# A change to a kernel

A Trainium2 kernel in raw Bass. Each change is traced through the code before it is run; then its result is given, and at the end why.

## The kernel

This version passes the check below. Parts that the changes do not touch are left out, as marked.

~~~python
from contextlib import ExitStack
import numpy as np
import concourse.bass as bass
from concourse import mybir
F32 = mybir.dt.float32
F32R = mybir.dt.float32r
I32 = mybir.dt.int32
U32 = mybir.dt.uint32
U8 = mybir.dt.uint8
U16 = mybir.dt.uint16
BF16 = mybir.dt.bfloat16
ALU = mybir.AluOpType
ACT = mybir.ActivationFunctionType
AX = mybir.AxisListType
P = 128
B, S, DM = 32, 256, 512
H, DH = 16, 32
KC = DM // P
HG = P // DH
BK = 64
# ... lines 21 to 26 left out
NE, DP = 8, 32
PB = P // B
NR = (S + NE * (PB - 1)) // PB
# ... lines 30 to 35 left out
def wait_alone(eng, sem, value, passed):
    wait(eng, sem, value)
    if not isinstance(value, int):
        eng.sem_inc(passed, 1)
def wait(eng, sem, value):
    if isinstance(value, int) and value <= 0:
        return
    eng.wait_ge(sem, value)
# ... lines 44 to 66 left out
        self.groups = B // nb
# ... lines 68 to 85 left out
        self.groups = B // self.nb
        self.tiles = self.groups * self.c
def kernel_program(nc, x, x_t, ctx_t, mask, pad, wq, wk, wv, wo, sigs_t, wf, bf, ident_d, choose_d, slots_d, place_d, pe_t, out):
    x1 = nc.dram_tensor("x1_scratch", (B * S, DM + 2), F32, kind="Internal").ap()
    top = ExitStack()
    with top:
        def sb(name, shape, dt=F32, stack=top):
            return stack.enter_context(nc.sbuf_tensor(name, shape, dt))
        def sem(name):
            return top.enter_context(nc.semaphore(name))
        pS = top.enter_context(nc.psum_tensor("pS", [P, 2, 2 * 512], F32))
        pT = top.enter_context(nc.psum_tensor("pT", [P, 2, 512], F32))
        pA = top.enter_context(nc.psum_tensor("pA", [P, 2, 512], F32))
        ident = sb("ident", [P, P])
        neg_half = sb("neg_half", [P, 1])
        gather_rows = sb("gather_rows", [P, NR], I32)
        scatter_rows = sb("scatter_rows", [P, NR], I32)
        expert_of = sb("expert_of", [1, NR], I32)
# ... lines 104 to 109 left out
        bias_all = sb("bias_all", [P, NE, DM])
# ... lines 111 to 145 left out
        SHORT = h = Short()
# ... lines 147 to 182 left out
        cnt_i = sb("cnt_i", [P, 2, NE], I32, prep)
        cnt = sb("cnt", [P, NE], F32, prep)
        cnt_upto = sb("cnt_upto", [P, NE, NE], F32, prep)
        starts = sb("starts", [P, NE], F32, prep)
        match = sb("match", [P, 2, 2, PB * NR], BF16, prep)
        rows_f = sb("rows_f", [P, 2, NR], F32, prep)
        expert_f = sb("expert_f", [1, NR, NE - 1], F32, prep)
        started = sb("started", [1, NR], F32, prep)
# ... lines 191 to 198 left out
        h.y_mom = sb("y_mom", [P, 2, 2], F32, st)
        st.close()
        c_before, c_expert, c_first, c_upto, c_batch, c_pos = columns(choose, CHOOSE)
# ... lines 202 to 225 stand in the diff
        ident_loaded = sem("ident_loaded")
        ones_set = sem("ones_set")
        half_set = sem("half_set")
# ... lines 229 to 236 left out
        bias_loaded = sem("bias_loaded")
# ... lines 238 to 246 left out
        x_loaded = [sem(f"x_loaded_{r}") for r in range(2 * SHORT.c)]
# ... lines 248 to 278 left out
        y_stored = [sem(f"y_stored_{b}") for b in range(2)]
# ... lines 280 to 318 left out
        def load_expert_set(sp, experts):
            for t in experts:
                load_expert(sp, t)
        def load_bias(sp):
            sp.dma_start(bias_all[:].rearrange("p t n -> p (t n)"),
                         bf.rearrange("(a t) n -> a (t n)", a=1).broadcast_to([P, NE * DM])).then_inc(bias_loaded, 16)
        def full_sync(sp, f):
            c = f.c
            def load_x(g, q):
# ... lines 328 to 331 left out
                sp.dma_start(f.x_sb[:, q, :], x[bass.ds(row, P), :]).then_inc(all_x_loaded[q], 16)
# ... lines 333 to 342 left out
            def load_mask(g):
                b0 = first_batch(g)
                wait_alone(sp, all_bias_ready, g * c, sync_passed)
                for n in range(f.nbk):
                    sp.dma_start(f.mask_u8[:, :, n, :],
                                 mask[f.first_block + n, :, bass.ds(b0, f.nb)].rearrange("p b q k -> p (b q) k"))\
                        .then_inc(all_mask_in, 16)
                sp.dma_start(f.pad_u8[:], pad[:, bass.ds(b0, f.nb)].rearrange("p b q -> p (b q)")).then_inc(all_mask_in, 16)
            def store_y(i, q):
                row = sp.snap(i * (c * P) + q * P) if not isinstance(i, int) else i * c * P + q * P
                sp.wait_ge(y_ready, i * c + q + 1)
                sp.dma_start(x1[bass.ds(row, P), :], f.y_sb[:, q % 2, :]).then_inc(y_stored[q % 2], 16)
# ... lines 355 to 363 left out
            with sp.Fori(1, f.groups) as i:
                group(i)
            sp.wait_ge(all_kt_done, f.groups * f.nt)
# ... lines 367 to 373 stand in the diff
            c = f.c
            def ctx_low(g):
                wait(pool, all_ctx_hi_ready, g + 1)
                pool.tensor_tensor(f.ctx_lo[:].rearrange("p c s k -> p s c k"), f.ctx_raw[:],
                                   f.ctx_hi[:].bitcast(F32).rearrange("p c s k -> p s c k"), ALU.subtract)\
                    .then_inc(all_ctx_lo_ready, 1)
            def rstd(g, q):
                n = g * c + q
                wait_alone(pool, all_mom_ready, n + 1, pool_passed)
                pool.tensor_scalar(f.rstd[:, q, 0:1], f.mom[:, q, 1:2], EPS, None, ALU.add).then_inc(all_var_ready, 1)
# ... lines 384 to 386 left out
                pool.tensor_scalar(f.rstd[:, q, 2:3], f.mom[:, q, 0:1], f.rstd[:, q, 1:2], -1.0,
                                   ALU.mult, ALU.mult).then_inc(all_shift_ready, 1)
            def y_rstd(i, q):
# ... lines 390 to 393 left out
                pool.tensor_scalar(f.y_mom[:, q % 2, 1:2], f.y_mom[:, q % 2, 1:2], EPS, None, ALU.add).then_inc(y_var_ready, 1)
                pool.wait_ge(y_var_ready, n + 1)
                pool.tensor_tensor(y[:, DM + 1:DM + 2], f.y_mom[:, q % 2, 1:2], neg_half[:], ALU.pow).then_inc(y_ready, 1)
            def mask_bias(g):
                wait_alone(pool, all_mask_in, 16 * (f.nbk + 1) * (g + 1), pool_passed)
                pool.tensor_scalar(f.pad_big[:], f.pad_u8[:], BIG, None, ALU.mult).then_inc(all_pad_ready, 1)
                wait(pool, all_s_drained, g * (c * f.nbk))
                wait_alone(pool, all_pad_ready, g + 1, pool_passed)
                for q in range(c):
                    pool.tensor_scalar(f.bias[:, q].rearrange("p n k -> p (n k)"),
                                       f.mask_u8[:, q].rearrange("p n k -> p (n k)"),
                                       f.pad_big[:, q:q + 1], -BIG, ALU.mult, ALU.add).then_inc(all_bias_ready, 1)
# ... lines 406 to 409 left out
                mask_bias(i)
                for q in range(c):
                    y_rstd(i, q)
# ... lines 413 to 420 stand in the diff
                act.wait_ge(all_ctx_loaded, 16 * f.slots * (g + 1))
                wait(act, all_v_done, f.nt * g)
                act.copy(f.ctx_hi[:].rearrange("p c s k -> p s c k"), f.ctx_raw[:]).then_inc(all_ctx_hi_ready, 1)
            def xt_high(g, q):
                act.wait_ge(all_xt_done, g * c + q + 1)
                act.copy(f.xt_hi[:, :, q * P:(q + 1) * P], pT[:, q % 2, :].rearrange("p (c n) -> p c n", c=KC))\
                    .then_inc(all_xt_hi_ready, 1)
            def k_copy(g, t):
                act.wait_ge(all_k_done, g * f.nt + t + 1)
                act.copy(f.k_sb[:], pA[:, a_banks("K0")[0], :]).then_inc(all_a_drained[a_banks("K0")[0]], 1)
            def kt_copy(g, t):
                if isinstance(g, int) and g == 0:
# ... lines 433 to 435 left out
                for h in range(HG):
                    r = slice(h * DH, (h + 1) * DH)
                    src = pA[r, b, :].rearrange("p (c s k) -> p c s k", c=KC, s=2)
                    for s in range(2):
                        ins = act.copy(f.kd[r, 2 * t + s, :, (h % 2) * BK:(h % 2 + 1) * BK], src[:, :, s, :])
                ins.then_inc(all_a_drained[b], 1)
            def v_copy(g):
                for t in range(f.nt):
                    act.wait_ge(all_v_done, g * f.nt + t + 1)
                    src = pA[:, a_banks("V0")[0], :].rearrange("p (r e c) -> p r e c", r=H // 2, e=2)
                    for s in range(2):
                        for e in range(2):
                            ins = act.copy(f.vd[e * BK:(e + 1) * BK, 2 * t + s, :, e * DH:(e + 1) * DH],
                                           src[s * BK:(s + 1) * BK, :, e, :])
                    ins.then_inc(all_a_drained[a_banks("V0")[0]], 1)
            def q_copy(g, m):
                act.wait_ge(all_q_done, g * KC + m + 1)
                b = a_banks(f"Q{m}")[0]
                act.copy(f.qt[:, m, :], pA[:, b, 0:c * P]).then_inc(all_a_drained[b], 1)
# ... lines 455 to 464 left out
            def normalise(g, q):
                n = g * c + q
                wait(act, all_shift_ready, n + 1)
                wait(act, all_xt_done, n + 1 - c)
                act.activation(f.xn[:, q, :], f.x_sb[:, q, :], ACT.Identity, bias=f.rstd[:, q, 2:3],
                               scale=f.rstd[:, q, 1:2]).then_inc(all_xn_ready, 1)
            def ot_high(i, q):
                act.wait_ge(all_ot_done, i * c + q + 1)
                wait(act, op_done, i * c + q)
                act.copy(f.ot_hi[:].rearrange("p c n -> p (c n)"), pT[:, q % 2, :]).then_inc(ot_hi_ready, 1)
            def group(i):
                ctx_high(i)
                for q in range(c):
                    normalise(i, q)
# ... lines 479 to 487 left out
                    exps(i, q)
                    pt_copy(i, q)
                    ot_high(i, q)
# ... lines 491 to 498 stand in the diff
            dve.memset(f.vd[:], 0.0).then_inc(all_zeroed, 1)
            def moments(g, q):
                n = g * c + q
# ... lines 502 to 506 left out
            def xt_low(g, q):
                dve.wait_ge(all_xt_hi_ready, g * c + q + 1)
                t = slice(q * P, (q + 1) * P)
                dve.tensor_tensor(f.xt_lo[:, :, t], pT[:, q % 2, :].rearrange("p (c n) -> p c n", c=KC),
                                  f.xt_hi[:, :, t].bitcast(F32), ALU.subtract).then_inc(all_t_drained[q % 2], 2)
            def mask_scores(i, q):
# ... lines 513 to 515 left out
                for k in range(f.nbk):
# ... lines 517 to 519 left out
                    dve.tensor_tensor(f.s_sb[:, k, :].rearrange("p (h k) -> p h k", h=H),
                                      pS[:, ring, :].rearrange("p (h k) -> p h k", h=H),
                                      f.bias[:, q, k:k + 1, :].broadcast_to([P, H, BK]), ALU.add).then_inc(all_s_drained, 1)
# ... lines 523 to 525 left out
            def shift_scores(i, q):
                dve.wait_ge(all_max_ready, i * c + q + 1)
                for k in range(f.nbk):
                    t = f.s_sb[:, k, :].rearrange("p (h k) -> p h k", h=H)
                    dve.scalar_tensor_tensor(t, f.row[:, q % 2, 0, :].unsqueeze(2).broadcast_to([P, H, BK]), FLOOR, t,
                                             ALU.max, ALU.subtract).then_inc(all_shifted, 1)
            def row_sums(i, q):
# ... lines 533 to 535 left out
                dve.tensor_reduce(f.row[:, q % 2, 1, :], t, AX.XY, ALU.add).then_inc(all_sum_ready, 1)
# ... lines 537 to 555 left out
            def residual(i, q):
                b, _ = f.output_read(i, q)
                dve.wait_ge(op_done, i * c + q + 1)
                wait(dve, y_stored[q % 2], 16 * (i * (c // 2) + q // 2))
                dve.tensor_tensor(f.y_sb[:, q % 2, 0:DM], pA[:, b, :], f.x_sb[:, q, :], ALU.add).then_inc(all_a_drained[b], 1)
# ... lines 561 to 578 left out
                    ot_low(i, q)
                    residual(i, q)
                    y_moments(i, q)
# ... lines 582 to 588 stand in the diff
                wait(pe, all_t_drained[b], f.t.before(i, name, b))
            def a_free(i, name):
                b = a_banks(name)[0]
# ... lines 592 to 596 left out
            def three(dst, lhs, rhs, k, last):
                for n, (a, b) in enumerate(((0, 0), (0, 1), (1, 0))):
                    mm = pe.matmul(dst, lhs[a], rhs[b], start=(k == 0 and n == 0), stop=(last and n == 2))
                return mm
            def transpose_x(i, q):
# ... lines 602 to 604 left out
                for k in range(KC):
                    mm = pe.transpose(pT[:, b, k * P:(k + 1) * P], f.xn[:, q, k * P:(k + 1) * P], ident[:])
# ... lines 607 to 710 left out
        def short_sync(sp, h):
# ... lines 712 to 728 left out
            def store_y(t):
                sp.wait_ge(y_ready, t + 1)
                sp.dma_start(x1[t * P:(t + 1) * P, :], h.y_sb[:, t % 2, :]).then_inc(y_stored[t % 2], 16)
# ... lines 732 to 749 left out
            def tiles():
# ... lines 751 to 756 left out
            def each_tile():
                for t in range(h.tiles):
                    g, q = divmod(t, h.c)
                    if q == 0 and g + 2 < h.groups:
                        load_ctx(g + 2)
                        load_xt(g + 2)
                    if q == 0 and g + 1 < h.groups:
                        load_mask(g + 1)
                    if 2 <= t and t + 6 < h.tiles:
                        load_x(t + 6)
                    if t >= 2:
                        store_y(t - 2)
                    if t == h.tiles - 5:
# ... lines 770 to 784 stand in the diff
        def short_gpsimd(pool, h):
            def ctx_low(g):
                pool.wait_ge(ctx_hi_ready, g + 1)
                pool.tensor_tensor(h.ctx_lo[:, g % 2].rearrange("p c s k -> p s c k"), h.ctx_raw[:],
                                   h.ctx_hi[:, g % 2].bitcast(F32).rearrange("p c s k -> p s c k"), ALU.subtract)\
                    .then_inc(ctx_lo_ready, 1)
            def xt_low(g):
                for k in range(KC):
                    pool.wait_ge(xt_hi_ready, KC * g + k + 1)
                    pool.tensor_tensor(h.xt_lo[:, k, :], h.xt_raw[:, k, :], h.xt_hi[:, k, :].bitcast(F32), ALU.subtract)\
                        .then_inc(xt_lo_ready, 1)
            def rstd(t):
# ... lines 797 to 799 left out
                pool.tensor_scalar(r[:, 0:1], h.mom[:, t % h.c, 1:2], EPS, None, ALU.add).then_inc(var_ready, 1)
# ... lines 801 to 803 left out
                pool.tensor_scalar(r[:, 2:3], r[:, 1:2], -SCALE, None, ALU.mult).then_inc(scale_ready, 1)
            def y_rstd(t):
# ... lines 806 to 808 left out
                pool.tensor_scalar(m[:, 1:2], m[:, 1:2], EPS, None, ALU.add).then_inc(y_var_ready, 1)
                pool.wait_ge(y_var_ready, t + 1)
                pool.tensor_tensor(y[:, DM + 1:DM + 2], m[:, 1:2], neg_half[:], ALU.pow).then_inc(y_ready, 1)
            def mask_bias(g):
                pool.wait_ge(mask_in, 32 * (g + 1))
                pool.tensor_scalar(h.pad_big[:], h.pad_u8[:], BIG, None, ALU.mult).then_inc(pad_ready, 1)
                wait(pool, s_drained, h.c * (g - 1))
                pool.wait_ge(pad_ready, g + 1)
                for q in range(h.c):
                    pool.tensor_scalar(h.bias[:, (h.c * g + q) % (2 * h.c), :], h.mask_u8[:, q, :],
                                       h.pad_big[:, q:q + 1], -BIG, ALU.mult, ALU.add).then_inc(bias_ready, 1)
# ... lines 820 to 837 left out
            def tiles():
                for t in range(h.tiles):
                    g, q = divmod(t, h.c)
                    if t >= 2:
                        y_rstd(t - 2)
                    if t + 2 < h.tiles:
                        rstd(t + 2)
                    if q == 1 and g + 1 < h.groups:
                        mask_bias(g + 1)
                    if t + 1 < h.tiles:
                        normalise_p(t + 1)
                    if q == 1 and g + 2 < h.groups:
# ... lines 850 to 857 stand in the diff
        def short_scalar(act, h):
            def bank(b):
                return pS[:, 1, b * 512:(b + 1) * 512]
            def ctx_high(g):
                act.wait_ge(ctx_loaded, 16 * h.nb * (g + 1))
                wait(act, v_done, g - 1)
                act.copy(h.ctx_hi[:, g % 2].rearrange("p c s k -> p s c k"), h.ctx_raw[:]).then_inc(ctx_hi_ready, 1)
            def xt_high(g):
                act.wait_ge(xt_loaded, 16 * (g + 1))
                wait(act, q_done, KC * g)
                for k in range(KC):
                    act.copy(h.xt_hi[:, k, :], h.xt_raw[:, k, :]).then_inc(xt_hi_ready, 1)
            def k_copy(g):
                act.wait_ge(k_done, g + 1)
                act.copy(h.k_sb[:], bank(0)).then_inc(q_drained[0], 1)
            def kt_copy(g):
# ... lines 874 to 876 left out
                for j in range(HG):
                    r = slice(j * DH, (j + 1) * DH)
                    src = pS[r, 1, 512:1024].rearrange("p (c s k) -> p c s k", c=KC, s=2)
                    for s in range(2):
                        ins = act.copy(h.kd[r, g % 2, s, :, (j % 2) * BK:(j % 2 + 1) * BK], src[:, :, s, :])
                ins.then_inc(q_drained[1], 1)
            def v_copy(g):
                act.wait_ge(v_done, g + 1)
                src = bank(1).rearrange("p (r e c) -> p r e c", r=H // 2, e=2)
                for s in range(2):
                    for e in range(2):
                        ins = act.copy(h.vd[e * BK:(e + 1) * BK, g % 2, s, :, e * DH:(e + 1) * DH],
                                       src[s * BK:(s + 1) * BK, :, e, :])
                ins.then_inc(q_drained[1], 1)
            def q_copy(g, m):
                act.wait_ge(q_done, KC * g + m + 1)
                act.copy(h.qt[:, g % 2, m, :], bank(m % 2)).then_inc(q_drained[m % 2], 1)
# ... lines 894 to 898 left out
            def pt_copy(t):
                for b in range(2):
                    act.wait_ge(pt_done, 2 * t + b + 1)
                    act.copy(h.pt[:, 4 * b:4 * b + 4, :].rearrange("p r n -> p (r n)"), pT[:, b, :]).then_inc(p_copied, 1)
            def ot_high(t):
                act.wait_ge(pv_done, t + 1)
                wait(act, op_done, t)
                act.copy(h.ot_hi[:].rearrange("p c n -> p (c n)"), pA[:, 0, :]).then_inc(ot_hi_ready, 1)
            def w_high(n, raw, loaded, c):
                act.wait_ge(loaded, 16)
                act.copy(w_hi[n][:, c, :], raw[:, c * DM:(c + 1) * DM]).then_inc(w_hi_ready[n], 1)
# ... lines 910 to 912 left out
            act.dma_start(ident[:], ident_d).then_inc(ident_loaded, 16)
# ... lines 914 to 927 left out
            act.copy(w_hi["v"][:].rearrange("p c n -> p (c n)"), wv_raw[:]).then_inc(w_hi_ready["v"], 1)
# ... lines 929 to 931 left out
            act.copy(w_hi["o"][:].rearrange("p c n -> p (c n)"), wo_raw[:]).then_inc(w_hi_ready["o"], 1)
# ... lines 933 to 940 left out
            def tiles():
                for t in range(h.tiles):
                    g, q = divmod(t, h.c)
                    pt_copy(t)
                    if q == 1 and g + 2 < h.groups:
                        ctx_high(g + 2)
                    if q == 2 and g + 2 < h.groups:
                        xt_high(g + 2)
                    ot_high(t)
                    if t + 2 < h.tiles:
                        exps(t + 2)
                    if q == 0 and g + 1 < h.groups:
                        q_copy(g + 1, 1)
                        q_copy(g + 1, 2)
                    if q == 1 and g + 1 < h.groups:
                        q_copy(g + 1, 3)
                    if q == 2 and g + 1 < h.groups:
                        v_copy(g + 1)
                    if q == 2 and g + 2 < h.groups:
                        k_copy(g + 2)
# ... lines 961 to 969 stand in the diff
                r = t % (2 * h.c)
                dve.wait_ge(x_loaded[r], 16 * (t // (2 * h.c) + 1))
                dve.bn_stats(h.stat[:, t % 2, :], h.x_sb[:, r, :]).then_inc(stat_ready, 1)
# ... lines 973 to 975 left out
            def mask_scores(t):
# ... lines 977 to 979 left out
                dve.tensor_tensor(h.s_sb[:, t % h.c, :].rearrange("p (h k) -> p h k", h=H),
                                  pS[:, 0, :].rearrange("p (h k) -> p h k", h=H),
                                  h.bias[:, t % (2 * h.c):t % (2 * h.c) + 1, :].broadcast_to([P, H, BK]), ALU.add)\
# ... lines 983 to 988 left out
                dve.scalar_tensor_tensor(p, h.row[:, t % h.c, 0, :].unsqueeze(2).broadcast_to([P, H, BK]), FLOOR, p,
                                         ALU.max, ALU.subtract).then_inc(shifted, 1)
            def row_sums(t):
                row = h.row[:, t % h.c]
                dve.wait_ge(exp_ready, t + 1)
                dve.tensor_reduce(row[:, 1, :], h.s_sb[:, t % h.c, :].rearrange("p (h k) -> p h k", h=H),
                                  AX.X, ALU.add).then_inc(sum_ready, 1)
# ... lines 996 to 1004 left out
            def residual(t):
                dve.wait_ge(op_done, t + 1)
                wait(dve, y_stored[t % 2], 16 * (t // 2))
# ... lines 1008 to 1016 left out
            def done(ins):
                step[0] += 1
                ins.then_inc(rv, 1)
                dve.wait_ge(rv, step[0])
            def low(n, raw):
                dve.wait_ge(w_hi_ready[n], 1)
                dve.tensor_tensor(w_lo[n][:].rearrange("p c n -> p (c n)"), raw[:],
                                  w_hi[n][:].rearrange("p c n -> p (c n)").bitcast(F32), ALU.subtract)\
                    .then_inc(w_lo_ready[n], 1)
# ... lines 1026 to 1049 left out
            for c in range(KC):
                part = wq_raw[:, c * DM:(c + 1) * DM]
                dve.scalar_tensor_tensor(part, pT[:, 0, :], -1.0 / DM, part, ALU.mult, ALU.add).then_inc(wq_centred, 1)
# ... lines 1053 to 1081 left out
            dve.tensor_scalar(short_flag[:], pA[0:1, 1, 300:301], 0.0, None, ALU.is_equal).then_inc(flag_ready, 1)
            mask_scores(0)
            dve.wait_ge(rp, 3)
            done(dve.tensor_scalar(rows_f[:, 0, :], pT[:, 1, NR:2 * NR], c_batch, None, ALU.add))
            done(dve.tensor_scalar(rows_f[:, 1, :], pT[:, 1, 0:NR], -float(OOB), float(OOB), ALU.mult, ALU.add))
            done(dve.tensor_copy(gather_rows[:], rows_f[:, 0, :]))
            done(dve.tensor_tensor(scatter_rows[:], rows_f[:, 0, :], rows_f[:, 1, :], ALU.add))
# ... lines 1089 to 1091 left out
            def tiles():
                for t in range(h.tiles):
                    if t + 1 < h.tiles:
                        row_sums(t + 1)
                    if t + 2 < h.tiles:
                        mask_scores(t + 2)
                    if t > 0:
                        residual(t - 1)
                    ot_low(t)
                    if t > 0:
# ... lines 1102 to 1110 stand in the diff
                for n, (a, b) in enumerate(((0, 0), (0, 1), (1, 0))):
                    mm = pe.matmul(dst, lhs[a], rhs[b], start=(k == 0 and n == 0), stop=(k == KC - 1 and n == 2))
                return mm
# ... lines 1114 to 1116 left out
            def keys(part, g, k):
                return part[:, g % 2, k].rearrange("p s k -> p (s k)")
# ... lines 1119 to 1210 left out
            pe.matmul(pA[:, 1, 128:128 + NE], c_before, oh[1], start=False, stop=True).then_inc(rp, 1)
# ... lines 1212 to 1215 left out
            pe.matmul(pA[0:1, 1, 300:301], early[:], ones[:, 0:1], start=True, stop=True).then_inc(early_sum, 1)
# ... lines 1217 to 1227 left out
            def tiles():
                for t in range(h.tiles):
                    g, q = divmod(t, h.c)
                    transpose_p(t)
                    if t + 2 < h.tiles:
# ... lines 1233 to 1236 left out
                    if q == 0 and g + 1 < h.groups:
                        project_q(g + 1, 1)
                        project_q(g + 1, 2)
                    if q == 1 and g + 1 < h.groups:
                        project_q(g + 1, 3)
                    if q == 2 and g + 1 < h.groups:
                        project_v(g + 1)
                    if q == 2 and g + 2 < h.groups:
                        project_k(g + 2)
                    if q == 3 and g + 2 < h.groups:
                        transpose_k(g + 2)
# ... lines 1248 to 1253 stand in the diff
                    eng.wait_ge(x_loaded[r], 16)
                eng.wait_ge(ident_loaded, 16)
                eng.wait_ge(zeroed, 4)
                eng.wait_ge(bias_ready, SHORT.c)
                eng.wait_ge(mom_ready, 3)
                eng.wait_ge(scale_ready, 2)
                eng.wait_ge(ctx_lo_ready, 2)
                eng.wait_ge(xt_lo_ready, 2 * KC)
                eng.wait_ge(w_lo_ready["k"], KC)
                eng.wait_ge(w_lo_ready["q"], KC)
                eng.wait_ge(w_lo_ready["v"], 1)
                eng.wait_ge(w_lo_ready["o"], 1)
                eng.wait_ge(q_drained[0], 5)
                eng.wait_ge(q_drained[1], 5)
                eng.wait_ge(s_done, 2)
                eng.wait_ge(shifted, 2)
                eng.wait_ge(exp_ready, 2)
                eng.wait_ge(p_ready, 1)
                eng.wait_ge(rv, MATCHED + 7)
            def either(eng, short_part, full_part):
                eng.wait_ge(flag_ready, 1)
                short = eng.value_load(short_flag[0:1, 0:1], min_val=0, max_val=1)
                with eng.If(short == 1):
                    short_part()
                with eng.Else():
                    prologue_over(eng)
                    full_part(eng, FULL)
            @block.sync
            def _(sp):
                either(sp, short_sync(sp, SHORT), full_sync)
# ... lines 1284 to 1446 stand in the diff
    ang = (pos * div).astype(np.float32)
    pe = np.zeros((S, DP), np.float32)
    pe[:, 0::2] = np.sin(ang)
    pe[:, 1::2] = np.cos(ang)
    return np.ascontiguousarray(pe.T)
def route_tables():
    p = np.arange(P)
    before = (p[:, None] < p[None, :]).astype(np.float32)
    slot = np.concatenate([PB * np.arange(NR) + i for i in range(PB)])
    place = np.stack([(p // B == i) for i in range(PB)]).astype(np.float32)
    upto = (np.arange(NE)[None, :] < np.arange(NE)[:, None]).astype(np.float32)
    rows = lambda v: np.broadcast_to(np.asarray(v, np.float32)[None, :], (P, len(v)))
    choose = np.concatenate([before, rows(np.arange(NE) - NE), rows(np.arange(NE) - 2 * NE), rows(upto.reshape(-1)),
                             (S * (p % B))[:, None], np.stack([p, P + p], axis=1)], axis=1)
    slots = np.concatenate([rows(slot), rows(np.arange(NR))], axis=1)
# ... lines 1462 to 1500 left out
~~~

## The check

Each version is built for the chip and then run in the instruction-level simulator with its race detector on. The run must end, and the outputs must be finite and agree with the reference within bounds. A version can fail by a data race, a semaphore race, a deadlock, NaN or inf, wrong values, a read of memory that it has not written, or a refusal by the build. The simulator fills memory that was never written with NaN and refuses most reads of bytes that still belong to an earlier tile.

## Change 1, to the kernel above

~~~diff
--- before.py
+++ after.py
@@ -202,24 +202,27 @@
         c_slot, c_block = columns(slots, SLOTS)
         attn_stack.close()
         wf_hl = sb("wf_hl", [P, NE, 2 * KC * DM], F32R)
-        EARLY = (0, 1, 2, 4, 5)
-        POOL_LOW = EARLY[:4]
-        LATE = (6, 7, 3)
+        FIRST_FREE, LATER_FREE, LAST_FREE = (0, 1, 2, 4, 5), (6, 7), (3,)
         wf_loaded = [sem(f"wf_loaded_{t}") for t in range(NE)]
         wf_hi_ready = [sem(f"wf_hi_ready_{t}") for t in range(NE)]
-        wf_lo_pool = sem("wf_lo_pool")
-        wf_lo_dve = sem("wf_lo_dve")
+        wf_lo_ready = sem("wf_lo_ready")
         def part_of(t, n):
             return wf_hl[:, t, n * KC * DM:(n + 1) * KC * DM]
         def load_expert(sp, t):
             sp.dma_start(part_of(t, 1).bitcast(F32).rearrange("p (c n) -> p c n", c=KC),
                          wf[t].rearrange("(c p) n -> p c n", p=P)).then_inc(wf_loaded[t], 16)
-        def expert_high(act, t):
-            act.wait_ge(wf_loaded[t], 16)
-            act.copy(part_of(t, 0), part_of(t, 1).bitcast(F32)).then_inc(wf_hi_ready[t], 1)
-        def expert_low(eng, t):
-            eng.wait_ge(wf_hi_ready[t], 1)
-            return eng.tensor_tensor(part_of(t, 1), part_of(t, 1).bitcast(F32), part_of(t, 0).bitcast(F32), ALU.subtract)
+        def expert_high(act, t, c):
+            if c == 0:
+                act.wait_ge(wf_loaded[t], 16)
+            part = slice(c * DM, (c + 1) * DM)
+            act.copy(part_of(t, 0)[:, part], part_of(t, 1)[:, part].bitcast(F32)).then_inc(wf_hi_ready[t], 1)
+        def expert_low(dve, t, c):
+            dve.wait_ge(wf_hi_ready[t], c + 1)
+            part = slice(c * DM, (c + 1) * DM)
+            ins = dve.tensor_tensor(part_of(t, 1)[:, part], part_of(t, 1)[:, part].bitcast(F32),
+                                    part_of(t, 0)[:, part].bitcast(F32), ALU.subtract)
+            if c == KC - 1:
+                ins.then_inc(wf_lo_ready, 1)
         mask_loaded = sem("mask_loaded")
         chosen_loaded = sem("chosen_loaded")
         slots_loaded = sem("slots_loaded")
@@ -367,7 +370,7 @@
             sp.wait_ge(all_q_done, f.groups * KC)
             sp.wait_ge(all_v_done, f.groups * f.nt)
             sp.wait_ge(op_done, f.groups * c)
-            load_expert_set(sp, (0, 1, 2, 4, 5, 6, 7, 3))
+            load_expert_set(sp, FIRST_FREE + LATER_FREE + LAST_FREE)
             for b in range(2):
                 sp.wait_ge(y_stored[b], 16 * f.groups * c // 2)
         def full_gpsimd(pool, f):
@@ -413,8 +416,6 @@
             group(0)
             with pool.Fori(1, f.groups) as i:
                 group(i)
-            for t in POOL_LOW:
-                expert_low(pool, t).then_inc(wf_lo_pool, 1)
         def full_scalar(act, f):
             c = f.c
             def ctx_high(g):
@@ -491,8 +492,8 @@
             group(0)
             with act.Fori(1, f.groups) as i:
                 group(i)
-            for t in EARLY:
-                expert_high(act, t)
+            for n in range(KC):
+                expert_high(act, 0, n)
         def full_vector(dve, f):
             c = f.c
             dve.memset(f.kd[:], 0.0).then_inc(all_zeroed, 1)
@@ -582,7 +583,8 @@
             group(0)
             with dve.Fori(1, f.groups) as i:
                 group(i)
-            expert_low(dve, 5).then_inc(wf_lo_dve, 1)
+            for n in range(KC):
+                expert_low(dve, 0, n)
         def full_tensor(pe, f):
             c = f.c
             def t_free(i, name, b):
@@ -770,15 +772,15 @@
                         sp.wait_ge(kt_done, h.groups)
                         sp.wait_ge(q_done, KC * h.groups)
                         sp.wait_ge(v_done, h.groups)
-                        load_expert_set(sp, EARLY)
+                        load_expert_set(sp, FIRST_FREE)
                     if t == h.tiles - 2:
                         sp.wait_ge(s_done, h.tiles)
                         sp.wait_ge(s_drained, h.tiles)
-                        load_expert_set(sp, LATE[:2])
+                        load_expert_set(sp, LATER_FREE)
                 store_y(h.tiles - 2)
                 store_y(h.tiles - 1)
                 sp.wait_ge(op_done, h.tiles)
-                load_expert_set(sp, LATE[2:])
+                load_expert_set(sp, LAST_FREE)
                 for b in range(2):
                     sp.wait_ge(y_stored[b], 16 * h.tiles // 2)
             return tiles
@@ -850,8 +852,6 @@
                         ctx_low(g + 2)
                     if q == 2 and g + 2 < h.groups:
                         xt_low(g + 2)
-                    if g == h.groups - 1:
-                        expert_low(pool, POOL_LOW[q]).then_inc(wf_lo_pool, 1)
                 y_rstd(h.tiles - 2)
                 y_rstd(h.tiles - 1)
             return tiles
@@ -961,9 +961,9 @@
                     if q == 3 and g + 2 < h.groups:
                         kt_copy(g + 2)
                         q_copy(g + 2, 0)
-                    if g == h.groups - 1:
-                        expert_high(act, EARLY[q])
-                expert_high(act, EARLY[4])
+                    if t == h.tiles - 2:
+                        for n in range(KC):
+                            expert_high(act, 0, n)
             return tiles
         def short_vector(dve, h):
             def moments(t):
@@ -1102,9 +1102,10 @@
                         y_moments(t - 1)
                     if t + 3 < h.tiles:
                         moments(t + 3)
+                for n in range(KC):
+                    expert_low(dve, 0, n)
                 residual(h.tiles - 1)
                 y_moments(h.tiles - 1)
-                expert_low(dve, EARLY[4]).then_inc(wf_lo_dve, 1)
             return tiles
         def short_tensor(pe, h):
             def three(dst, lhs, rhs, k):
@@ -1248,6 +1249,140 @@
                         project_q(g + 2, 0)
                 project_o(h.tiles - 1)
             return tiles
+        R = 6
+        xg = sb("xg", [P, R, DM + 2])
+        xb = sb("xb", [P, 2, DM])
+        xn2 = sb("xn2", [P, 2, DM])
+        x2_hi = sb("x2_hi", [P, 2, DM], F32R)
+        x2_lo = sb("x2_lo", [P, 2, DM], F32R)
+        y2 = sb("y2", [P, 3, DM])
+        xb_ready = sem("xb_ready")
+        gathered = [sem(f"gathered_{r}") for r in range(R)]
+        xn2_ready = sem("xn2_ready")
+        x2t_done = sem("x2t_done")
+        x2_hi_ready = sem("x2_hi_ready")
+        x2_lo_ready = sem("x2_lo_ready")
+        f_done = sem("f_done")
+        y2_ready = sem("y2_ready")
+        scattered = [sem(f"scattered_{r}") for r in range(R)]
+        def experts_gpsimd(pool):
+            last_row = pool.to_reg(B * S - 1)
+            def gather(j):
+                r = j % R
+                wait(pool, y2_ready, j + 1 - R)
+                pool.indirect_dma_start(xg[:, r, :], None, x1,
+                                        bass.IndirectOffsetOnAxis(ap=gather_rows[:, j:j + 1], axis=0))\
+                    .then_inc(gathered[r], 16)
+            def scatter(j):
+                pool.wait_ge(y2_ready, j + 1)
+                pool.indirect_dma_start(out, bass.IndirectOffsetOnAxis(ap=scatter_rows[:, j:j + 1], axis=0),
+                                        y2[:, j % 3, :], None, bounds_check=last_row, oob_is_err=False)\
+                    .then_inc(scattered[j % R], 16)
+            for b in range(2):
+                pool.wait_ge(y_stored[b], 16 * SHORT.tiles // 2)
+            for j in range(R - 1):
+                gather(j)
+            for j in range(NR):
+                if j + R - 1 < NR:
+                    gather(j + R - 1)
+                scatter(j)
+            for r in range(R):
+                pool.wait_ge(scattered[r], 16 * len(range(r, NR, R)))
+        def experts_scalar(act):
+            def high(j):
+                act.wait_ge(x2t_done, j + 1)
+                wait(act, f_done, j - 1)
+                act.copy(x2_hi[:, j % 2, :], pT[:, j % 2, :]).then_inc(x2_hi_ready, 1)
+            for j in range(NR):
+                high(j)
+                t, c = divmod(KC + j, KC)
+                if t < NE:
+                    expert_high(act, t, c)
+        def experts_vector(dve):
+            def add_bias(j):
+                e = dve.value_load(expert_of[0:1, j:j + 1], min_val=0, max_val=NE - 1)
+                dve.tensor_tensor(xb[:, j % 2, :], xg[:, j % R, 0:DM],
+                                  bias_all[:, bass.ds(e, 1), :].rearrange("p a n -> p (a n)"), ALU.add)\
+                    .then_inc(xb_ready, 1)
+            def normalise(j):
+                r = j % R
+                wait(dve, x2t_done, j - 1)
+                dve.wait_ge(gathered[r], 16 * (j // R) + 16)
+                dve.tensor_scalar(xn2[:, j % 2, :], xg[:, r, 0:DM], xg[:, r, DM:DM + 1], xg[:, r, DM + 1:DM + 2],
+                                  ALU.subtract, ALU.mult).then_inc(xn2_ready, 1)
+            def low(j):
+                dve.wait_ge(x2_hi_ready, j + 1)
+                dve.tensor_tensor(x2_lo[:, j % 2, :], pT[:, j % 2, :], x2_hi[:, j % 2, :].bitcast(F32), ALU.subtract)\
+                    .then_inc(x2_lo_ready, 1)
+            def finish(j):
+                dve.wait_ge(f_done, j + 1)
+                if j >= 3:
+                    dve.wait_ge(scattered[(j - 3) % R], 16 * ((j - 3) // R) + 16)
+                dve.wait_ge(xb_ready, j + 1)
+                dve.tensor_tensor(y2[:, j % 3, :], pA[:, j % 2, :], xb[:, j % 2, :], ALU.add).then_inc(y2_ready, 1)
+            dve.wait_ge(bias_loaded, 16)
+            normalise(0)
+            low(0)
+            normalise(1)
+            add_bias(0)
+            for j in range(NR):
+                if j + 1 < NR:
+                    low(j + 1)
+                if j + 2 < NR:
+                    normalise(j + 2)
+                finish(j)
+                if j + 1 < NR:
+                    add_bias(j + 1)
+                t, c = divmod(KC + j, KC)
+                if t < NE:
+                    expert_low(dve, t, c)
+        def experts_tensor(pe):
+            def at(k, n):
+                return R * k + n, n % R, k + n // R
+            def is_block(k, n):
+                return not isinstance(k, int) or 0 <= R * k + n < NR
+            def transpose(k, n):
+                j, r, turn = at(k, n)
+                pe.wait_ge(xn2_ready, j + 1)
+                wait(pe, x2_lo_ready, j - 1)
+                for c in range(KC):
+                    mm = pe.transpose(pT[:, r % 2, c * P:(c + 1) * P], xn2[:, r % 2, c * P:(c + 1) * P], ident[:])
+                mm.then_inc(x2t_done, 1)
+            def expert(k, n):
+                j, r, turn = at(k, n)
+                e = pe.value_load(expert_of[0:1, bass.ds(j, 1)], min_val=0, max_val=NE - 1)
+                pe.wait_ge(wf_lo_ready, e + 1)
+                return e
+            def product(k, n, e):
+                j, r, turn = at(k, n)
+                wait(pe, y2_ready, j - 1)
+                pe.wait_ge(x2_lo_ready, j + 1)
+                hi, lo = x2_hi[:, r % 2, :], x2_lo[:, r % 2, :]
+                for c in range(KC):
+                    for m, (a, part) in enumerate(((hi, 0), (hi, 1), (lo, 0))):
+                        o = (part * KC + c) * DM
+                        w = wf_hl[:, bass.ds(e, 1), o:o + DM].rearrange("p a n -> p (a n)")
+                        mm = pe.matmul(pA[:, r % 2, :], a[:, c * P:(c + 1) * P], w,
+                                       start=(c == 0 and m == 0), stop=(c == KC - 1 and m == 2))
+                mm.then_inc(f_done, 1)
+            def body(k, n):
+                first = isinstance(k, int) and R * k + n == 0
+                if first:
+                    transpose(k, n + 1)
+                if is_block(k, n):
+                    e = expert(k, n)
+                if is_block(k, n + 1) and not first:
+                    transpose(k, n + 1)
+                if is_block(k, n):
+                    product(k, n, e)
+            turns = (NR - 5 - 1) // R
+            for n in range(-1, R):
+                body(0, n)
+            with pe.Fori(1, turns) as k:
+                for n in range(R):
+                    body(k, n)
+            for n in range(NR + 1 - R * turns):
+                body(turns, n)
         with nc.Block() as block:
             def prologue_over(eng):
                 for r in range(3):
@@ -1284,163 +1419,19 @@
             @block.gpsimd
             def _(pool):
                 either(pool, short_gpsimd(pool, SHORT), full_gpsimd)
+                experts_gpsimd(pool)
             @block.scalar
             def _(act):
                 either(act, short_scalar(act, SHORT), full_scalar)
+                experts_scalar(act)
             @block.vector
             def _(dve):
                 either(dve, short_vector(dve, SHORT), full_vector)
+                experts_vector(dve)
             @block.tensor
             def _(pe):
                 either(pe, short_tensor(pe, SHORT), full_tensor)
-        R = 6
-        xg = sb("xg", [P, R, DM + 2])
-        xb = sb("xb", [P, 2, DM])
-        xn2 = sb("xn2", [P, 2, DM])
-        x2_hi = sb("x2_hi", [P, 2, DM], F32R)
-        x2_lo = sb("x2_lo", [P, 2, DM], F32R)
-        y2 = sb("y2", [P, 3, DM])
-        wf_lo_ready = sem("wf_lo_ready")
-        xb_ready = sem("xb_ready")
-        gathered = [sem(f"gathered_{r}") for r in range(R)]
-        xn2_ready = sem("xn2_ready")
-        x2t_done = sem("x2t_done")
-        x2_hi_ready = sem("x2_hi_ready")
-        x2_lo_ready = sem("x2_lo_ready")
-        f_done = sem("f_done")
-        y2_ready = sem("y2_ready")
-        scattered = [sem(f"scattered_{r}") for r in range(R)]
-        def at(k, n):
-            return R * k + n, n % R, k + n // R
-        def blocks(eng, body):
-            turns = (NR - 5 - 1) // R
-            for n in range(-5, R):
-                body(0, n)
-            with eng.Fori(1, turns) as k:
-                for n in range(R):
-                    body(k, n)
-            for n in range(NR + 1 - R * turns):
-                body(turns, n)
-        def is_block(k, n):
-            return not isinstance(k, int) or 0 <= R * k + n < NR
-        with nc.Block() as block:
-            @block.gpsimd
-            def _(pool):
-                last_row = pool.to_reg(B * S - 1)
-                def gather(j):
-                    r = j % R
-                    wait(pool, y2_ready, j + 1 - R)
-                    pool.indirect_dma_start(xg[:, r, :], None, x1,
-                                            bass.IndirectOffsetOnAxis(ap=gather_rows[:, j:j + 1], axis=0))\
-                        .then_inc(gathered[r], 16)
-                def scatter(j):
-                    pool.wait_ge(y2_ready, j + 1)
-                    pool.indirect_dma_start(out, bass.IndirectOffsetOnAxis(ap=scatter_rows[:, j:j + 1], axis=0),
-                                            y2[:, j % 3, :], None, bounds_check=last_row, oob_is_err=False)\
-                        .then_inc(scattered[j % R], 16)
-                for j in range(R - 1):
-                    gather(j)
-                for j in range(NR):
-                    if j + R - 1 < NR:
-                        gather(j + R - 1)
-                    scatter(j)
-                for r in range(R):
-                    pool.wait_ge(scattered[r], 16 * len(range(r, NR, R)))
-            @block.scalar
-            def _(act):
-                def high(k, n):
-                    j, r, turn = at(k, n)
-                    act.wait_ge(x2t_done, j + 1)
-                    wait(act, f_done, j - 1)
-                    act.copy(x2_hi[:, r % 2, :], pT[:, r % 2, :]).then_inc(x2_hi_ready, 1)
-                def body(k, n):
-                    if is_block(k, n + 1):
-                        high(k, n + 1)
-                for t in LATE:
-                    expert_high(act, t)
-                blocks(act, body)
-            @block.vector
-            def _(dve):
-                def add_bias(k, n):
-                    j, r, turn = at(k, n)
-                    e = dve.value_load(expert_of[0:1, bass.ds(j, 1)], min_val=0, max_val=NE - 1)
-                    dve.tensor_tensor(xb[:, r % 2, :], xg[:, r, 0:DM],
-                                      bias_all[:, bass.ds(e, 1), :].rearrange("p a n -> p (a n)"), ALU.add)\
-                        .then_inc(xb_ready, 1)
-                def normalise(k, n):
-                    j, r, turn = at(k, n)
-                    wait(dve, x2t_done, j - 1)
-                    dve.wait_ge(gathered[r], 16 * turn + 16)
-                    dve.tensor_scalar(xn2[:, r % 2, :], xg[:, r, 0:DM], xg[:, r, DM:DM + 1], xg[:, r, DM + 1:DM + 2],
-                                      ALU.subtract, ALU.mult).then_inc(xn2_ready, 1)
-                def low(k, n):
-                    j, r, turn = at(k, n)
-                    dve.wait_ge(x2_hi_ready, j + 1)
-                    dve.tensor_tensor(x2_lo[:, r % 2, :], pT[:, r % 2, :], x2_hi[:, r % 2, :].bitcast(F32), ALU.subtract)\
-                        .then_inc(x2_lo_ready, 1)
-                def finish(k, n):
-                    j, r, turn = at(k, n)
-                    dve.wait_ge(f_done, j + 1)
-                    if is_block(k, n - 3):
-                        _, r3, turn3 = at(k, n - 3)
-                        dve.wait_ge(scattered[r3], 16 * turn3 + 16)
-                    dve.wait_ge(xb_ready, j + 1)
-                    dve.tensor_tensor(y2[:, r % 3, :], pA[:, r % 2, :], xb[:, r % 2, :], ALU.add).then_inc(y2_ready, 1)
-                def body(k, n):
-                    if is_block(k, n + 1):
-                        low(k, n + 1)
-                    if is_block(k, n + 2):
-                        normalise(k, n + 2)
-                    if isinstance(k, int) and R * k + n == 0:
-                        expert_low(dve, LATE[1])
-                        expert_low(dve, LATE[2]).then_inc(wf_lo_ready, NE - 3)
-                    if is_block(k, n):
-                        finish(k, n)
-                    if is_block(k, n + 1):
-                        add_bias(k, n + 1)
-                dve.wait_ge(bias_loaded, 16)
-                dve.wait_ge(wf_lo_pool, 4)
-                dve.sem_inc(wf_lo_ready, 3)
-                dve.wait_ge(wf_lo_dve, 1)
-                expert_low(dve, LATE[0])
-                blocks(dve, body)
-            @block.tensor
-            def _(pe):
-                def transpose(k, n):
-                    j, r, turn = at(k, n)
-                    pe.wait_ge(xn2_ready, j + 1)
-                    wait(pe, x2_lo_ready, j - 1)
-                    for c in range(KC):
-                        mm = pe.transpose(pT[:, r % 2, c * P:(c + 1) * P], xn2[:, r % 2, c * P:(c + 1) * P], ident[:])
-                    mm.then_inc(x2t_done, 1)
-                def expert(k, n):
-                    j, r, turn = at(k, n)
-                    e = pe.value_load(expert_of[0:1, bass.ds(j, 1)], min_val=0, max_val=NE - 1)
-                    pe.wait_ge(wf_lo_ready, e + 1)
-                    return e
-                def product(k, n, e):
-                    j, r, turn = at(k, n)
-                    wait(pe, y2_ready, j - 1)
-                    pe.wait_ge(x2_lo_ready, j + 1)
-                    hi, lo = x2_hi[:, r % 2, :], x2_lo[:, r % 2, :]
-                    for c in range(KC):
-                        for m, (a, part) in enumerate(((hi, 0), (hi, 1), (lo, 0))):
-                            o = (part * KC + c) * DM
-                            w = wf_hl[:, bass.ds(e, 1), o:o + DM].rearrange("p a n -> p (a n)")
-                            mm = pe.matmul(pA[:, r % 2, :], a[:, c * P:(c + 1) * P], w,
-                                           start=(c == 0 and m == 0), stop=(c == KC - 1 and m == 2))
-                    mm.then_inc(f_done, 1)
-                def body(k, n):
-                    first = isinstance(k, int) and R * k + n == 0
-                    if first:
-                        transpose(k, n + 1)
-                    if is_block(k, n):
-                        e = expert(k, n)
-                    if is_block(k, n + 1) and not first:
-                        transpose(k, n + 1)
-                    if is_block(k, n):
-                        product(k, n, e)
-                blocks(pe, body)
+                experts_tensor(pe)
 def position_table():
     pos = np.arange(S, dtype=np.float32)[:, None]
     div = np.exp(np.arange(0, DP, 2, dtype=np.float32) * np.float32(-np.log(10000.0) / DP))
~~~

### Trace

1. The hunks, in order.
- Line 202: the expert groups are renamed. `wf_lo_pool` and `wf_lo_dve` go and `wf_lo_ready` is declared here. `expert_high` and `expert_low` now work on one chunk `c` of DM = 512 columns of `wf_hl`, and `wf_lo_ready` rises by 1 at `c == KC - 1`.
- Line 367: the full path loads experts in the same order under new names.
- Lines 413 and 850: the Pool `expert_low` calls are removed.
- Lines 491 and 582: the full path splits expert 0 only, in four chunks, on ACT and DVE.
- Line 770: the short-path loads are renamed, at the same points.
- Line 961: ACT splits expert 0 at `t == h.tiles - 2`.
- Line 1102: DVE splits expert 0 before `residual(h.tiles - 1)`.
- Line 1248: `xg`, `xb`, `xn2`, `x2_hi`, `x2_lo`, `y2` and the expert semaphores are declared before the first Block. The four expert programs become functions. Pool gains a wait on `y_stored`.
- Line 1284: each engine calls its expert function inside the first Block, and the second Block is deleted.

2. Constants. KC = 4, PB = 128 // 32 = 4, NR = (256 + 8·3) // 4 = 70, R = 6, turns = 64 // 6 = 10. PE runs blocks n = -1..5 at k = 0, blocks 6..59 in the `Fori`, then `range(71 - 60)` gives 60..70, with 70 cut by `is_block`. All 70 blocks are covered. The dropped n = -5..-2 issued nothing on PE.

3. The removed Block boundary. The expert phase used to begin in a new Block, so whatever ordering that boundary gave is gone. What the first access of each engine now waits on:
- Pool: `pool.wait_ge(y_stored[b], 16 * SHORT.tiles // 2)`, then gathers of `x1` into `xg`. The count matches SP's final wait on the short path, so `x1` is complete. FULL's sizes are left out.
- DVE: `bias_loaded`, `gathered[0]`. PE: `xn2_ready`. ACT: `x2t_done`.
- The last two stores wait for `y_ready`, which `y_rstd` raises, the last one after `residual` and `op_done` of the last tile; the first wait inside `y_rstd` is left out. PE's writes to `pT` and `pA` follow `xn2_ready`, hence the gather, hence those stores. The PSUM banks of the attention phase are therefore released by this chain.

4. SBUF reuse. `wf_hl` is allocated after `attn_stack.close()` and lies over the attention buffers; the staged loads (FIRST_FREE, LATER_FREE, LAST_FREE) exist for that reason. It takes 8·4096·4 = 131072 bytes. The new buffers are allocated in the same sequence after it as before, since the Block between them allocates nothing printed, so the addresses and the total are unchanged. `xg` (6·514·4 = 12336 bytes) may lie over attention buffers such as `y_sb`; its first write follows all `y_stored` counts. The allocation lines that fix the overlap are left out.

5. Index tiles. `gather_rows` and `scatter_rows` are written by DVE under `done(...)` on `rv`, before `tiles()`. On the short path Pool does not wait on `rv`, but DVE waited on `rv` itself and later issued the work behind `y_ready` and `y_stored`, which carries the order to the gather. The writer of `expert_of` is in lines 1053 to 1081, left out; `rv` reaching `MATCHED + 7` in `prologue_over` suggests the same `done` pattern, and PE's `value_load` follows `xn2_ready`.

6. Splitting the weights. For expert t, chunk c: ACT waits `wf_loaded[t] >= 16` at c = 0, copies into part 0 and raises `wf_hi_ready[t]` to c+1. DVE waits for c+1 and overwrites only that chunk of part 1, which ACT has finished reading. `divmod(KC + j, KC)` gives expert 1 at j = 0..3, expert 3 at j = 8..11, expert 7 at j = 24..27; at j = 28 t = 8 and the split stops. `wf_lo_ready` rises in expert order 0..7, all from DVE. Only chunk 3 increments; the Trainium skill, PSUM page, states the VectorE queue is strict FIFO, and the four chunks touch disjoint bytes. The DMA's write to part 1 reaches DVE through ACT's wait and increment.

7. When does PE get expert e? PE in `expert` does `pe.wait_ge(wf_lo_ready, e + 1)` before `product` of block j. The increment for expert e ≥ 1 is issued by DVE at the end of trip 4e − 1, since chunk 3 of t = e has KC + j = 4e + 3. In that trip `finish(j)` comes first and waits `f_done >= j + 1`, so `wf_lo_ready` reaches e+1 only after PE has finished product 4e − 1. If block j uses expert e with j ≤ 4e − 1, PE waits for an increment that needs its own product: a cycle. The condition for progress is that expert e first appears at block ≥ 4e.

8. Is the condition met? NR = (S + NE·(PB−1)) // PB shows that 256 positions are grouped by expert into blocks of 4 positions, each expert padded to a multiple of 4. `starts`, `cnt_upto` and `upto` make cumulative starts, so `expert_of` rises with j. Expert e starts at the sum of ceil(count/4) over earlier experts. With an even split each expert holds 32 positions, 8 blocks, and expert e starts near 8e against a need of 4e. Expert 1 needs expert 0 to hold at least 13 positions, expert 2 needs 8 blocks before it, expert 7 needs 28. The choice appears to come from `pe_t` and `sigs_t`, the position table against signatures; such a routing can be uneven, and its lines and the inputs are left out. A small or empty expert 0 would stop PE at block 0..3. The old code had no such limit: all lows were done before `finish(0)`, and expert 0..2 were released at once.

9. ACT side of the same chain. ACT does `high(j)` then chunk j. `high(j)` needs `x2t_done >= j+1`; PE issues `transpose(j+1)` after `expert(j)` except at block 0. DVE trip j needs `low(j+1)`, hence `high(j+1)`, hence `transpose(j+1)`, behind `expert(j)`. This adds no tighter bound than j ≥ 4e. Expert 3's load follows `op_done` and waits on nothing in the expert phase.

10. Expert 0 in the attention phase. ACT at t = tiles−2 waits `wf_loaded[0]`, issued at t = tiles−5 after `kt_done`, `q_done`, `v_done`; the old code waited there earlier still, in the last group. DVE's four chunks before `residual(h.tiles - 1)` need only those ACT copies, which precede ACT's last tile. No cycle forms there.

11. Unrolled DVE order. `add_bias(j+1)` writes `xb[(j+1)%2]`, last read by `finish(j−1)`, with `finish(j)` between them, whose `f_done >= j+1` follows PE's `y2_ready` wait for j−1 only; at j = 1 the read by `finish(0)` is covered through `scattered` or through `finish(1)`'s wait `xb_ready >= 2`, raised by `add_bias(1)` after `finish(0)`, as in the old sequence, which was identical. `add_bias(0)` reads `xg[0]` after DVE's own wait on `gathered[0]`. DVE now performs 70 unrolled `value_load`s; whether registers suffice depends on the builder, not printed.

12. Weighing. The removed Block is replaced by the `y_stored` chain of step 3, and the chunk handshake of step 6 closes. The one structural fault is step 7: progress now depends on expert e not starting before block 4e, which a position-driven routing with a thin early expert breaks on every schedule. A refusal over registers or a race from the lost boundary is possible but not shown. The forecast is a deadlock at `pe.wait_ge(wf_lo_ready, e + 1)`, with a pass if the routing is near even.

Verdict before the run: it deadlocks (chance of passing: 36 in 100).

### Result

The version deadlocked.

~~~text
DeadlockException: Deadlock detected!
simulate(): machine quiescent with 6 timeline(s) still parked — deadlock:
  Core 0: PE waits for DVE, DVE waits for ACT, ACT waits for PE.
  The program has branches, so an instruction said to be still to come may never run.
  Core 0: PE is stuck at I-13449 (EventSemaphore, just before kernel.py:1349): wf_lo_ready (Sem116) is 1 and must be >= 2. DVE I-6375 (TensorTensor, kernel.py:222) would add 1, but comes 32 instructions after I-6298, where DVE is stuck; 6 more instructions would add to it.
  Core 0: DVE is stuck at I-6298 (TensorTensor, kernel.py:1315): x2_hi_ready (Sem244) is 2 and must be >= 3. ACT I-3810 (TensorCopy, kernel.py:1295) would add 1, but comes 1 instruction after I-3809, where ACT is stuck; 67 more instructions would add to it.
  Core 0: ACT is stuck at I-3809 (EventSemaphore, just before kernel.py:1295): x2t_done (Sem243) is 2 and must be >= 3. PE I-13453 (Matmult, kernel.py:1349) would add 1, but comes 4 instructions after I-13449, where PE is stuck; 19 more instructions would add to it.
  Core 0: PL is stuck at I-1941 (DMACopy, kernel.py:1278): y2_ready (Sem247) is 1 and must be >= 2. DVE I-6304 (TensorTensor, kernel.py:1322) would add 1, but comes 4 instructions after I-6298, where DVE is stuck; 68 more instructions would add to it.
  Core 0: SP is stuck at I-15170 (EventSemaphore): barrier_Pool_Activation_PE_DVE_SP_release (Sem97) is 0 and must be >= 1. PL I-15173 (EventSemaphore) would add 4, but comes 201 instructions after I-1941, where PL is stuck.
~~~

## Trying a fix

Step 7 found this fault. PE's `expert` needs `wf_lo_ready` 2 at block 1, since `x2t_done` is 2 and `y2_ready` is 1, but expert 1's chunk 3 comes in DVE trip 3. A repair that keeps this count must let every split finish without any progress that needs `expert(0)`, because block 0 may name any expert.

~~~diff
--- before.py
+++ after.py
@@ -1294,9 +1294,10 @@
                 wait(act, f_done, j - 1)
                 act.copy(x2_hi[:, j % 2, :], pT[:, j % 2, :]).then_inc(x2_hi_ready, 1)
-            for j in range(NR):
+            high(0)
+            for t in range(1, NE):
+                for c in range(KC):
+                    expert_high(act, t, c)
+            for j in range(1, NR):
                 high(j)
-                t, c = divmod(KC + j, KC)
-                if t < NE:
-                    expert_high(act, t, c)
         def experts_vector(dve):
             def add_bias(j):
@@ -1326,4 +1327,7 @@
             normalise(1)
             add_bias(0)
+            for t in range(1, NE):
+                for c in range(KC):
+                    expert_low(dve, t, c)
             for j in range(NR):
                 if j + 1 < NR:
@@ -1334,7 +1338,4 @@
                 if j + 1 < NR:
                     add_bias(j + 1)
-                t, c = divmod(KC + j, KC)
-                if t < NE:
-                    expert_low(dve, t, c)
         def experts_tensor(pe):
             def at(k, n):
~~~

ACT's splits need only the loads, and DVE's need only ACT, so `wf_lo_ready` reaches 8 without `expert(0)`. Keeping them behind `high(0)` leaves part 0 writes after the `y_stored`, gather and transpose chain, which protects the overlaid attention buffers. Counts and space are unchanged. A race hidden behind the early stop, in the later blocks or for experts 2 to 7, is the remaining risk; the printed waits cover these, so a pass is likely. Chance of passing: 87 in 100.

The patched version passed the check.

The pass confirms that the deadlock is gone; the patched version was not run on a chip. The patch cures the fault for any routing and gives up the spreading of experts 1 to 7's splits over the trips of the blocks. "ACT's splits need only the loads" is too narrow: they also follow `high(0)`, hence transpose 0, and DVE's also follow `normalise(1)`, hence gathers 0 and 1. None of these needs `expert(0)`. The overlay rests on left-out lines. DVE's splits could also stand just before `finish(0)`.

## Why change 1 failed

The rule comes from the code: `pe.wait_ge(wf_lo_ready, e + 1)` takes e from data, so the increments that it may need must not depend on anything that PE does after that wait. The same PE wait stood in the original kernel, where all increments were issued before `finish(0)`.

A chip would hang on these inputs too (not run): the Trainium skill, Debugging Trainium Hangs, lists unsatisfiable semaphore waits as a cause of hangs.

The trace in hindsight. Step 7 decided it: the bound of block 4e and the PE wait are right. The cycle closed through step 9's chain (`low`, `high`, transpose), which DVE meets before the `finish` that step 7 named.

Step 11 is false in "covered through `scattered`": that wait stands under `if j >= 3` and covers block j − 3. `finish(1)`'s wait `xb_ready >= 2`, the other ground that the step gives, is what is left. The patched version leaves that sequence in place.

Step 8 rested on left-out routing; the message settles that expert 1 starts at block 1, not 4. Steps 3, 4 and 5 rested on left-out lines. The build accepted the unrolled `value_load`s, which settles the register doubt. The patched version also lacks the Block boundary, and the simulator reported no race there.

To carry over. When the producers of a semaphore are moved into a loop that itself waits for the consumer, and the consumer waits for a count loaded from data, such as `e + 1`, find the trip that issues each increment and test it against the earliest trip at which the data can demand it, not against an even split.
